# A change to a kernel

A Trainium2 kernel in raw Bass. Each change is traced through the code before it is run; then its result is given, and at the end why.

## The inputs

The reference program's inputs, by name, type and shape:

~~~text
L0_attn_x: float32 [2, 2048, 256]
L0_attn_ln1_w: float32 [256]
L0_attn_ln1_b: float32 [256]
L0_attn_q_w: float32 [64, 256]
L0_attn_q_b: float32 [64]
L0_attn_k_w: float32 [64, 256]
L0_attn_k_b: float32 [64]
L0_attn_v_w: float32 [256, 256]
L0_attn_v_b: float32 [256]
L0_attn_o_w: float32 [256, 256]
L0_attn_o_b: float32 [256]
L0_attn_ln2_w: float32 [256]
L0_attn_ln2_b: float32 [256]
L0_attn_f1_w: float32 [1024, 256]
L0_attn_f1_b: float32 [1024]
L0_attn_f2_w: float32 [256, 1024]
L0_attn_f2_b: float32 [256]
L0_ffn_gate_w: float32 [8, 256]
L0_ffn_w1: float32 [8, 1024, 256]
L0_ffn_b1: float32 [8, 1024]
L0_ffn_w2: float32 [8, 256, 1024]
L0_ffn_b2: float32 [8, 256]
L0_c: float32 [2, 256]
L0_wmod: float32 [256, 1536]
~~~

## The kernel

This version passes the check below. Parts that the changes do not touch are left out, as marked.

~~~python
from contextlib import ExitStack
import numpy as np
import concourse.bass as bass
from concourse import mybir
F32 = mybir.dt.float32
F32R = mybir.dt.float32r
BF16 = mybir.dt.bfloat16
I32 = mybir.dt.int32
U32 = mybir.dt.uint32
ALU = mybir.AluOpType
ACT = mybir.ActivationFunctionType
AX_X = mybir.AxisListType.X
# ... lines 13 to 19 stand in the diff
    B, N, D = x.shape
    KD = D // P
    H = f1.shape[-1]
    MH = H // P
    E = w1.shape[0]
    T = B * N
    TT = 2
    NT = B * TT
    GB = TT * P
    GW = NT * P
    NG = N // GB
    NF = wqk.shape[-1] // 2
    DV = D + 2
    META = D
    ROW = D + 8
    TR = 2 * P
# ... lines 36 to 38 left out
    with ExitStack() as ctx:
        def sb(name, shape, dt=F32):
            return ctx.enter_context(nc.sbuf_tensor(name, shape, dt))
# ... lines 42 to 58 left out
        FFN = 1
        raw_up = sb("raw_up", [P, KD, H])
        raw_down = sb("raw_down", [P, MH, D])
        gate_sb = sb("gate_sb", [P, KD, E])
        mod = sb("mod", [P, B, 6, D])
        SA, CA, GA, SB_, CB, GATE_B = range(6)
# ... lines 65 to 79 left out
        below = sb("below", [P, P], BF16)
        ones_bf = sb("ones_bf", [P, P], BF16)
        expert_id = sb("expert_id", [P, E])
        slot_base = sb("slot_base", [P, E])
        neg_half = sb("neg_half", [P, NT])
        xa = sb("xa", [P, NT, D])
        hob = sb("hob", [P, NT, D])
        xn1 = sb("xn1", [P, NT, D])
# ... lines 88 to 90 left out
        h3t = raw_up[:, 0, :].rearrange("p (k n) -> p k n", k=KD)
# ... lines 92 to 95 left out
        kt = sb("kt", [P, NT, P])
        val = sb("val", [P, NT, DV])
        state = sb("state", [P, B, DV])
        h2 = sb("h2", [P, NT, D])
        xn2 = sb("xn2", [P, NT, D])
        res = sb("res", [P, NT, D])
        x2 = sb("x2", [P, NT, D])
        h3 = sb("h3", [P, NT, ROW])
        act_hi = sb_marked("act_hi", [P, MH, GW], F32R)
        act_lo = sb_marked("act_lo", [P, MH, GW], F32R)
        RING = 4
# ... lines 107 to 112 stand in the diff
        logits = sb("logits", [P, NT, E])
        top = sb("top", [P, NT, 8])
        top_at = sb("top_at", [P, NT, 8], U32)
        gap = sb("gap", [P, NT])
        e2 = sb("e2", [P, NT])
        e2p1 = sb("e2p1", [P, NT])
        chosen = sb("chosen", [P, 2, NT, E])
        picked = sb("picked", [P, NT, E], BF16)
        totals = sb("totals", [P, NT, E])
        place = sb("place", [P, NT, E])
# ... lines 123 to 154 left out
        cvec = sb("cvec", [P, KD, B])
        csig = sb("csig", [P, KD, B])
        TP = [bank("tp0"), bank("tp1")]
# ... lines 158 to 164 stand in the diff
        def S(name):
            if name not in s:
                s[name] = sem(name)
            return s[name]
        for name in """ld_mod ld_vec ld_attn ld_ffn ld_first ld_rows consts mod_w mod_c silu_e silu_rep mod_mm mod_ready
                prep_vec wvo_mm wvo_raw_ready wprep ffn_bias ffn_bias_mm bias_ready first_hi first_set pool_step dve_step
                x_loaded xr_loaded x2_stored scattered
# ... lines 172 to 183 stand in the diff
            return src.rearrange("b (g t p) d -> b g p t d", t=TT, p=P)[b, g]
        def bc(ap, shape):
# ... lines 186 to 190 left out
        def _(sp):
            sp.dma_start(cvec[:], c).then_inc(s["ld_mod"], 16)
            sp.dma_start(wmod_raw[:], wmod.rearrange("(k p) n -> p k n", p=P)).then_inc(s["ld_mod"], 16)
            for b in range(B):
                sp.dma_start(xa[:, TT * b:TT * b + TT, :], group_of(x, b, 0)).then_inc(s["x_loaded"], 16)
# ... lines 196 to 265 left out
        def _(pe):
# ... lines 267 to 300 left out
            for k in range(KD):
                last = pe.matmul(YP[:, 0:D], rep[:, 6 + k, :], o_raw[:, k, :], start=False, stop=(k == KD - 1))
# ... lines 303 to 305 left out
            for m in range(MH):
                for k in range(KD):
                    last = pe.matmul(FF[0][:, m:m + 1], raw_up[:, k, P * m:P * m + P],
                                     vec[:, LN2B.start + k:LN2B.start + k + 1], start=(k == 0), stop=(k == KD - 1))
            last.then_inc(s["ffn_bias_mm"], 1)
            def transpose_group(src, banks, done):
                for k in range(KD):
                    for t in range(NT):
                        last = pe.transpose(banks[k][:, P * t:P * t + P], src[:, t, P * k:P * k + P], ident[:])
                    last.then_inc(s[done], 1)
            def t1(a):
                pe.wait_ge(s["xn1_ready"], a + 1)
                pe.wait_ge(s["h2_ready"], a)
                pe.wait_ge(s["state_ready"], a * B)
                transpose_group(xn1, TP, "t1_done")
            def t2(f):
# ... lines 322 to 331 stand in the diff
                product(AT[0][:], lambda k: (wqk_hi[:, k, :], wqk_lo[:, k, :]),
                        lambda k: (xt1_hi[:, k, :], xt1_lo[:, k, :]), KD).then_inc(s["qk_done"], 1)
            def route(g):
                pe.wait_ge(s["t3_copied"], g * KD + KD)
                pe.wait_ge(s["x2_ready"], g + 1)
                for t in range(NT):
                    for k in range(KD):
                        last = pe.matmul(YP[:, E * t:E * t + E], h3t[:, k, P * t:P * t + P], gate_sb[:, k, :],
                                         start=(k == 0), stop=(k == KD - 1))
                last.then_inc(s["gate_done"], 1)
            def values(a):
                for j in range(2):
                    for t in (2 * j, 2 * j + 1):
                        tok = slice(P * t, P * t + P)
                        last = product(AT[1 + j][:, D * (t % 2):D * (t % 2) + D],
                                       lambda k: (xt1_hi[:, k, tok], xt1_lo[:, k, tok]),
                                       lambda k: (wvo_hi[:, k, :], wvo_lo[:, k, :]), KD)
# ... lines 349 to 362 stand in the diff
                            pe.wait_ge(s["act_split"], f * MH + m + 1)
                        first, last = m == 0, m == MH - 1
                        dst = down_bank[t][:, 0:D]
                        pe.matmul(dst, act_hi[:, m, tok], down_hi[FFN][:, m, :], start=first, stop=False)
                        pe.matmul(dst, act_hi[:, m, tok], down_lo[FFN][:, m, :], start=False, stop=False)
                        done = pe.matmul(dst, act_lo[:, m, tok], down_hi[FFN][:, m, :], start=False, stop=last)
                    done.then_inc(s["ff2_done"], 1)
            def keys_back(a):
                pe.wait_ge(s["qk_ready"], a + 1)
                for t in range(NT):
                    last = pe.transpose(AT[0][:, P * t:P * t + P], kz[:, P * t:P * t + P], ident[:])
                last.then_inc(s["kt_done"], 1)
            def scores(a):
                for b in range(B):
                    pe.wait_ge(s["v_ready"], a * B + b + 1)
                    q0 = GB * b
# ... lines 379 to 390 stand in the diff
                for b, t, dst in ((0, 0, AT[0]), (0, 1, AT[1]), (1, 0, AT[2]), (1, 1, TP[0])):
                    pe.wait_ge(s["masked"], a * B + b + 1)
                    q0 = GB * b + P * t
                    pe.matmul(dst[:, 0:DV], probs[:, b, P * t:P * t + P], val[:, TT * b, :], start=True, stop=False)
                    if t:
                        pe.matmul(dst[:, 0:DV], probs[:, b, 2 * P:3 * P], val[:, TT * b + 1, :], start=False, stop=False)
                    pe.matmul(dst[:, 0:DV], qk[:, q0:q0 + P], state[:, b, :], start=False, stop=True) \
# ... lines 398 to 404 stand in the diff
                if A:
# ... lines 406 to 444 stand in the diff
            pe.wait_ge(s["wprep"], 8)
            pe.wait_ge(s["mod_ready"], 6)
            iteration(0, True, False, False)
# ... lines 448 to 453 left out
            pe.drain().then_inc(s["phase1_over"], 1)
            def rows_back(g):
                pe.wait_ge(s["rows_loaded"], g * 16 + 16)
                pe.wait_ge(s["rt_lo_done"], g)
                for k in range(KD):
                    for t in range(2):
                        last = pe.transpose(TP[0][:, TR * k + P * t:TR * k + P * t + P], rows[:, t, P * k:P * k + P], ident[:])
                last.then_inc(s["rt_done"], 1)
# ... lines 462 to 497 left out
        def _(act):
            steps = [0]
            def step(ins):
                steps[0] += 1
                ins.then_inc(s["act_step"], 1)
                act.wait_ge(s["act_step"], steps[0])
# ... lines 504 to 506 left out
            act.activation(csig[:], cvec[:], ACT.Exp, scale=-1.0).then_inc(s["silu_e"], 1)
            act.wait_ge(s["ld_vec"], 16 * 5)
            act.wait_ge(s["ld_ffn"], 16 * 6)
            for k in range(KD):
                act.activation(up_hi[FFN][:, k, :], raw_up[:, k, :], ACT.Identity,
                               scale=vec[:, LN2W.start + k:LN2W.start + k + 1]).then_inc(s["ffn_bias"], 1)
# ... lines 513 to 515 left out
            def head(hi, banks, done, sem_out, base):
                for k in range(KD):
                    act.wait_ge(s[done], base + k + 1)
                    act.activation(hi[:, k, :], banks[k][:], ACT.Copy).then_inc(s[sem_out], 1)
            def gelu(f, chunks):
                for m in chunks:
                    act.wait_ge(s["ff1_done"], f * MH + m + 1)
                    act.wait_ge(s["act_split"], f * MH + max(0, m - RING + 1))
# ... lines 524 to 544 stand in the diff
                if A:
                    act.wait_ge(s["kt_done"], i + 1)
                    act.wait_ge(s["kv_done"], i * B)
# ... lines 548 to 565 stand in the diff
            def rows_head(g):
                act.wait_ge(s["rt_done"], g + 1)
                act.activation(rt_hi, TP[0][:].rearrange("p (k n) -> p k n", k=KD), ACT.Copy) \
                    .then_inc(s["rt_hi_done"], 1)
            rows_head(1)
            with act.Fori(0, E // 2) as pair:
                for w in (0, 1):
# ... lines 573 to 575 left out
                    act.wait_ge(s["up_loaded"], e * 16 + 16)
                    act.activation(up_hi[1 - w][:], raw_up[:], ACT.Copy).then_inc(s["up_hi_ready"], 1)
                    act.wait_ge(s["relu_done"], first * MH)
# ... lines 579 to 581 left out
                    with act.Fori(0, tiles) as i:
                        g = first + i
                        act.wait_ge(s["l2_done"], g * 2)
                        for m in range(MH):
                            act.wait_ge(s["l1_done"], g * MH + m + 1)
                            act.wait_ge(s["r_split"], g * MH + max(0, m - RING + 1))
                            act.activation(r_ring[:, m % RING, :], up_bank[m % 4][:, 0:TR], ACT.Relu,
                                           bias=b1_cur[:, m:m + 1])
# ... lines 590 to 593 left out
        def _(dve):
            steps = [0]
            base = [0]
            def step(ins):
                steps[0] += 1
                ins.then_inc(s["dve_step"], 1)
            def settle():
                dve.wait_ge(s["dve_step"], base[0] + steps[0])
# ... lines 602 to 625 left out
            dve.wait_ge(s["ld_vec"], 16 * 5)
            for n, src in enumerate((LN1B, VB)):
# ... lines 628 to 637 stand in the diff
                alone(dve)
# ... lines 639 to 657 stand in the diff
                for b in range(B):
                    dve.wait_ge(s["mod_mm"], 2 * n + b + 1)
# ... lines 660 to 665 left out
                    src = bk[:, D * other:D * other + D]
                    dst = mod[:, b, 2 * n + other, :]
                    if n == 0:
                        V.tensor_scalar(dst, src, 1.0, None, ALU.add).then_inc(s["mod_ready"], 1)
                    else:
# ... lines 671 to 675 left out
                        if n == 2:
                            step(V.tensor_scalar(mod[:, b, CB, :], mod[:, b, CB, :], 1.0, None, ALU.add))
                        settle()
# ... lines 679 to 685 stand in the diff
                step(V.tensor_scalar(wqk_raw[:, k, :], wqk_raw[:, k, :], 1.0, None, ALU.mult)
                     if False else V.tensor_scalar(elu[:, P * k:P * k + P], wqk_raw[:, k, :],
                                                   vec[:, LN1W.start + k:LN1W.start + k + 1], None, ALU.mult))
# ... lines 689 to 692 left out
            V.tensor_tensor(wqk_lo[:], ewqk, wqk_hi[:].bitcast(F32), ALU.subtract).then_inc(s["wprep"], 1)
            dve.wait_ge(s["wvo_mm"], 1)
            V.tensor_copy(wvo_raw, FF[1][:].rearrange("p (k n) -> p k n", k=KD)).then_inc(s["wvo_raw_ready"], 1)
# ... lines 696 to 699 left out
            V.tensor_copy(wvo_hi[:], h2[:, 0:2, :]).then_inc(s["wprep"], 1)
# ... lines 701 to 722 left out
            V.tensor_tensor(f1b[:], f1b[:], FF[0][:, 0:MH], ALU.add).then_inc(s["bias_ready"], 1)
# ... lines 724 to 726 left out
            def rest(hi, lo, banks, hi_done, lo_done, n):
                for k in range(KD):
# ... lines 729 to 737 stand in the diff
                settle()
                V.tensor_copy(kz[0:NF, :], qk[NF:P, :]).then_inc(s["qk_ready"], 1)
            def values_out(a):
                dve.wait_ge(s["kv_done"], a * B)
                for b in range(B):
                    dve.wait_ge(s["v_done"], a * B + b + 1)
                    V.tensor_tensor(val[:, TT * b:TT * b + TT, 0:D], AT[1 + b][:].rearrange("p (t n) -> p t n", t=TT),
                                    bvo_bc[:, None, :].broadcast_to([P, TT, D]), ALU.add).then_inc(s["v_ready"], 1)
            def split_act(f, chunks):
                for m in chunks:
                    dve.wait_ge(s["gelu_done"], f * MH + m + 1)
                    V.tensor_tensor(act_lo[:, m, :], gelu_ring[:, m % RING, :], act_hi[:, m, :].bitcast(F32),
                                    ALU.subtract).then_inc(s["act_split"], 1)
            def best_two(g):
                dve.wait_ge(s["gate_done"], g + 1)
# ... lines 753 to 758 left out
                V.tensor_tensor(gap[:], top[:, :, 1], top[:, :, 0], ALU.subtract).then_inc(s["gap_ready"], 1)
# ... lines 760 to 765 left out
                step(V.tensor_scalar(token[:], token[:], float(GB), None, ALU.add))
                for c_ in range(2):
                    step(V.tensor_tensor(chosen[:, c_, :, :], expert_id[:, None, :].broadcast_to([P, NT, E]),
# ... lines 769 to 786 stand in the diff
                        step(V.tensor_tensor(place[:, t + 1:NT, :], place[:, t + 1:NT, :],
                                             totals[:, t:t + 1, :].broadcast_to([P, NT - 1 - t, E]), ALU.add))
                    step(V.tensor_tensor(next_slot[:], next_slot[:], totals[:, t, :], ALU.add))
# ... lines 790 to 794 left out
                V.tensor_copy(pos_u[:], pos[:]).then_inc(s["pos_ready"], 1)
            def mask(a):
                for b in range(B):
                    dve.wait_ge(s["s_done"], a * B + b + 1)
                    V.tensor_tensor(probs[:, b, :], AT[1 + b][:, 0:3 * P], causal[:], ALU.mult).then_inc(s["masked"], 1)
            def attended(a):
                dve.wait_ge(s["hob_ready"], a + 1)
                dve.wait_ge(s["res_ready"], a)
                for t, bk in enumerate((AT[0], AT[1], AT[2], TP[0])):
                    dve.wait_ge(s["av_done"], a * NT + t + 1)
                    step(V.tensor_scalar(rden[:, t:t + 1], bk[:, D:D + 1], ATTN_EPS, None, ALU.add))
                settle()
                step(V.reciprocal(rden[:], rden[:]))
                settle()
                for t, bk in enumerate((AT[0], AT[1], AT[2], TP[0])):
                    last = V.scalar_tensor_tensor(h2[:, t, :], bk[:, 0:D], rden[:, t:t + 1], hob[:, t, :],
                                                  ALU.mult, ALU.add)
# ... lines 812 to 822 stand in the diff
                for t in range(NT):
                    dve.wait_ge(s["ff2_done"], f * NT + t + 1)
                    V.tensor_tensor(x2[:, t, :], down_bank[t][:, 0:D], mod[:, t // TT, GA, :], ALU.mult) \
# ... lines 826 to 858 stand in the diff
                        .then_inc(s["first_set"], 1)
# ... lines 860 to 872 stand in the diff
            iteration(1, True, True, False, True)
            start = steps[0]
# ... lines 875 to 965 left out
        def _(pool):
# ... lines 967 to 969 left out
            def step(ins):
                steps[0] += 1
                ins.then_inc(s["pool_step"], 1)
            def settle():
                pool.wait_ge(s["pool_step"], base[0] + steps[0])
# ... lines 975 to 994 left out
            for t in range(2):
                G_.memset(pad_rows[:, t, META + 4:META + 5], float(T)).then_inc(s["pads_ready"], 1)
            step(G_.iota(skip_u[:], pattern=[[0, 1]], base=T, channel_multiplier=0))
# ... lines 998 to 1008 stand in the diff
                    step(G_.tensor_tensor(part, part, mod[:, b, one_plus:one_plus + 1, :].broadcast_to([P, TT, D]), ALU.mult))
                settle()
                for b in range(B):
                    part = dst[:, TT * b:TT * b + TT, 0:D]
                    last = G_.tensor_tensor(part, part, mod[:, b, shift:shift + 1, :].broadcast_to([P, TT, D]), ALU.add)
                last.then_inc(s[done], 1)
            def h_of(n):
                pool.wait_ge(s["xa_normed"], n + 1)
                modulate(xa, CA, SA, "h_ready")
            def h_plus_ob(n):
                pool.wait_ge(s["h2_ready"], n)
                pool.wait_ge(s["h_ready"], n + 1)
                G_.tensor_tensor(hob[:], xa[:], ob_bc[:, None, :].broadcast_to([P, NT, D]), ALU.add) \
# ... lines 1022 to 1035 stand in the diff
                settle()
                for b in range(B):
                    part = h2[:, TT * b:TT * b + TT, :]
                    step(G_.tensor_tensor(part, part, mod[:, b, GA:GA + 1, :].broadcast_to([P, TT, D]), ALU.mult))
                settle()
# ... lines 1041 to 1062 stand in the diff
            h_of(0)
            power(1, 0)
# ... lines 1065 to 1073 left out
            with pool.Fori(2, NG - 1) as i:
                base[0] = (i - 2) * POOL_ROUND
                iteration(i, True, True, True, True)
            assert steps[0] - start == POOL_ROUND, steps[0] - start
            base[0] = (NG - 4) * POOL_ROUND
            iteration(NG - 1, True, True, True, False)
            def load_up(e):
                G_.dma_start(raw_up[:], w1[e].rearrange("(k p) n -> p k n", p=P)).then_inc(s["up_loaded"], 16)
            def load_down(e):
                G_.dma_start(raw_down[:], w2[e].rearrange("(m p) n -> p m n", p=P)).then_inc(s["down_loaded"], 16)
            iteration(NG, False, True, True, False)
            pool.wait_ge(s["act_split"], NG * MH)
            load_down(1)
            pool.wait_ge(s["gate_done"], NG)
            load_up(1)
            iteration(NG + 1, False, False, True, False)
            pool.drain().then_inc(s["phase1_over"], 2)
            pool.wait_ge(s["phase1_over"], 5)
            pool.wait_ge(s["table_ready"], 1)
            pool.wait_ge(s["x2_stored"], 16 * B * NG)
            for t in range(2):
                G_.indirect_dma_start(out.rearrange("b n d -> (b n) d"),
                                      bass.IndirectOffsetOnAxis(ap=skip_u[:, 0:1], axis=0),
                                      pad_rows[:, t, 0:D], None, bounds_check=T - 1, oob_is_err=False,
                                      compute_op=ALU.add).then_inc(s["summed"], 16)
            pool.wait_ge(s["first_set"], 2)
            G_.memset(e2[:], 0.0).then_inc(s["down_ready"], 1)
            with pool.Fori(0, E // 2) as pair:
                for w in (0, 1):
# ... lines 1103 to 1105 left out
                    pool.wait_ge(s["down_loaded"], e * 16 + 16)
# ... lines 1107 to 1173 left out
~~~

## The check

Each version is built for the chip and then run in the instruction-level simulator with its race detector on. The run must end, and the outputs must be finite and agree with the reference within bounds. A version can fail by a data race, a semaphore race, a deadlock, NaN or inf, wrong values, a read of memory that it has not written, or a refusal by the build. The simulator fills memory that was never written with NaN and refuses most reads of bytes that still belong to an earlier tile.

## Change 1, to the kernel above

~~~diff
--- before.py
+++ after.py
@@ -13,7 +13,7 @@
 P = 128
 LN_EPS = 1e-5
 ATTN_EPS = 1e-6
-DVE_ROUND = 67
+DVE_ROUND = 69
 POOL_ROUND = 7
 def adaln_moe_program(nc, x, c, wmod, wqk, qk_b, ln1_w, ln1_b, v_w, v_b, o_w, o_b, ln2_w, ln2_b,
                       f1, f1_b, f2, f2_b, gate, w1, b1, w2, b2, out):
@@ -107,6 +107,8 @@
         gelu_ring = raw_down[:, :, :].rearrange("p (r m) d -> p r (m d)", r=RING)
         stats = sb("stats", [P, NT, 6])
         mv = [sb(f"mv{n}", [P, NT, 2]) for n in range(4)]
+        neg_mean = [None] + [sb(f"neg_mean{n}", [P, NT]) for n in (1, 2)]
+        shift = [None] + [sb(f"shift{n}", [P, NT]) for n in (1, 2)]
         ve = [sb(f"ve{n}", [P, NT]) for n in range(4)]
         rstd = [sb(f"rstd{n}", [P, NT]) for n in range(4)]
         rden = sb("rden", [P, NT])
@@ -158,7 +160,8 @@
         AT = [bank("at0"), bank("at1"), bank("at2")]
         FF = [bank("ff0"), bank("ff1")]
         YP = bank("yp")
-        down_bank = [YP, FF[0], FF[1], YP]
+        down_bank = [FF[0], FF[1], YP, AT[0]]
+        carry_bank = [TP[1], YP]
         up_bank = [FF[0], FF[1], AT[0], AT[1]]
         y_bank = [YP, AT[2]]
         s = {}
@@ -172,12 +175,17 @@
                 t1_done t2_done t3_done qk_done v_done kt_done s_done av_done kv_done ff1_done ff2_done
                 gate_done rank_done t1_hi t2_hi t3_copied elu_exp gate_exp gelu_done kt_copied
                 t1_lo t2_lo ve_ready rstd_ready xa_normed h_ready hob_ready xn1_ready elu_min qk_ready
-                v_ready act_split gap_ready picked_ready pos_ready masked h2_ready state_ready xn2_ready
-                ff2_read x2_ready h3_normed h3_ready res_ready phase1_over
+                v_ready act_split gap_ready picked_ready pos_ready weights_ready masked h2_ready state_ready xn2_ready
+                ff2_read x2_ready h3_ready res_ready phase1_over
                 table_ready padded rows_loaded up_loaded down_loaded up_hi_ready up_ready down_hi_ready down_ready rt_done l1_done l2_done relu_done rt_hi_done
                 r_split rt_lo_done meta_read y_ready summed b2_loaded gb_ready pads_ready act_step
-                passed ve1_ready ve2_ready ve3_ready rs1_ready rs2_ready rs3_ready""".split():
+                passed ve1_ready ve2_ready ve3_ready rs1_ready rs2_ready rs3_ready shift1_ready shift2_ready""".split():
             S(name)
+        NORM_A, NORM_1, NORM_2, NORM_B = range(4)
+        VE = ["ve_ready", "ve1_ready", "ve2_ready", "ve3_ready"]
+        RS = ["rstd_ready", "rs1_ready", "rs2_ready", "rs3_ready"]
+        SHIFTED = [None, "shift1_ready", "shift2_ready"]
+        NORMED = [None, "xn1_ready", "xn2_ready"]
         def alone(eng):
             eng.sem_inc(s["passed"], 1)
         def group_of(src, b, g):
@@ -322,10 +330,14 @@
                 pe.wait_ge(s["xn2_ready"], f + 1)
                 pe.wait_ge(s["h2_ready"], f + 1)
                 transpose_group(xn2, [AT[1], AT[2]], "t2_done")
-            def t3(g):
+            def t3(g, A):
                 pe.wait_ge(s["h3_ready"], g + 1)
-                pe.wait_ge(s["gelu_done"], g * MH + MH)
-                transpose_group(h3, FF, "t3_done")
+                if A:
+                    pe.wait_ge(s["t1_lo"], (g + 3) * KD)
+                else:
+                    pe.wait_ge(s["h2_ready"], NG)
+                    pe.wait_ge(s["state_ready"], NG * B)
+                transpose_group(h3, TP, "t3_done")
             def queries_keys(a):
                 pe.wait_ge(s["t1_hi"], a * KD + KD)
                 pe.wait_ge(s["t1_lo"], a * KD + KD)
@@ -349,14 +361,17 @@
                     last.then_inc(s["v_done"], 1)
             def ffn_up(f, chunks):
                 for m in chunks:
-                    pe.wait_ge(s["gelu_done"], f * MH + max(0, m - 1))
+                    if m < 2:
+                        pe.wait_ge(s["x2_ready"], f)
+                    else:
+                        pe.wait_ge(s["gelu_done"], f * MH + m - 1)
                     hid = slice(P * m, P * m + P)
                     product(FF[m % 2][:], lambda k: (up_hi[FFN][:, k, hid], up_lo[FFN][:, k, hid]),
                             lambda k: (xt2_hi[:, k, :], xt2_lo[:, k, :]), KD).then_inc(s["ff1_done"], 1)
             def ffn_down(f, tiles):
                 for t in tiles:
-                    if t == NT - 1:
-                        pe.wait_ge(s["ff2_read"], f * NT + 1)
+                    if t < 2:
+                        pe.wait_ge(s["gelu_done"], f * MH + MH - 1 + t)
                     tok = slice(P * t, P * t + P)
                     for m in range(MH):
                         if t == 0:
@@ -379,12 +394,11 @@
                     pe.matmul(AT[1 + b][:, 0:GB], kz[:, q0:q0 + P], qk[:, q0:q0 + GB], start=True, stop=True)
                     pe.matmul(AT[1 + b][:, GB:GB + P], kz[:, q0 + P:q0 + GB], qk[:, q0 + P:q0 + GB],
                               start=True, stop=True).then_inc(s["s_done"], 1)
-            def ranks(g, groups_attended):
+            def ranks(g):
                 pe.wait_ge(s["picked_ready"], g + 1)
-                pe.wait_ge(s["state_ready"], groups_attended * B)
                 flat_picked = picked[:, :, :].rearrange("p t e -> p (t e)")
-                pe.matmul(TP[1][:, 0:NT * E], below[:], flat_picked, start=True, stop=True)
-                pe.matmul(TP[1][:, NT * E:2 * NT * E], ones_bf[:], flat_picked, start=True, stop=True) \
+                pe.matmul(YP[:, 2 * NT * E:3 * NT * E], below[:], flat_picked, start=True, stop=True)
+                pe.matmul(YP[:, 3 * NT * E:4 * NT * E], ones_bf[:], flat_picked, start=True, stop=True) \
                     .then_inc(s["rank_done"], 1)
             def attend(a):
                 pe.wait_ge(s["kt_copied"], a + 1)
@@ -398,7 +412,7 @@
                         .then_inc(s["av_done"], 1)
             def carry(a, b):
                 for t in range(TT):
-                    last = pe.matmul(TP[1][:, 0:DV], kt[:, TT * b + t, :], val[:, TT * b + t, :],
+                    last = pe.matmul(carry_bank[b][:, 0:DV], kt[:, TT * b + t, :], val[:, TT * b + t, :],
                                      start=(t == 0), stop=(t == TT - 1))
                 last.then_inc(s["kv_done"], 1)
             def iteration(i, A, F, G):
@@ -406,39 +420,51 @@
                     t1(i)
                 if F:
                     t2(i - 1)
+                if A:
+                    if G:
+                        pe.wait_ge(s["x2_ready"], i - 1)
+                    queries_keys(i)
+                if F:
+                    pe.wait_ge(s["t2_hi"], (i - 1) * KD + KD)
+                    pe.wait_ge(s["t2_lo"], (i - 1) * KD + KD)
+                if A:
+                    values(i)
+                if F:
+                    ffn_up(i - 1, range(0, 2))
+                if A:
+                    keys_back(i)
+                    scores(i)
+                if F:
+                    ffn_up(i - 1, range(2, 5))
                 if G:
-                    t3(i - 2)
-                if A:
-                    queries_keys(i)
+                    t3(i - 2, A)
+                if F:
+                    ffn_up(i - 1, range(5, 6))
                 if G:
                     route(i - 2)
-                if F:
-                    pe.wait_ge(s["t2_hi"], (i - 1) * KD + KD)
-                    pe.wait_ge(s["t2_lo"], (i - 1) * KD + KD)
-                if A:
-                    values(i)
-                if F:
-                    ffn_up(i - 1, range(0, 2))
-                if A:
-                    keys_back(i)
-                    scores(i)
-                if F:
-                    ffn_up(i - 1, range(2, 5))
+                if A:
+                    attend(i)
+                if F:
+                    ffn_up(i - 1, range(6, 7))
                 if G:
-                    ranks(i - 2, i if A else NG)
-                if F:
-                    ffn_up(i - 1, range(5, 8))
-                if A:
-                    attend(i)
+                    ranks(i - 2)
+                if F:
+                    ffn_up(i - 1, range(7, 8))
+                if A:
+                    carry(i, 0)
+                if F:
+                    ffn_down(i - 1, (0,))
+                if A:
                     if G:
                         pe.wait_ge(s["pos_ready"], i - 1)
-                    carry(i, 0)
-                if F:
-                    ffn_down(i - 1, (0, 1))
-                if A:
-                    pe.wait_ge(s["state_ready"], i * B + 1)
                     carry(i, 1)
                 if F:
+                    ffn_down(i - 1, (1,))
+                    if A:
+                        pe.wait_ge(s["state_ready"], i * B + B)
+                        pe.wait_ge(s["h2_ready"], i + 1)
+                    elif G:
+                        pe.wait_ge(s["pos_ready"], i - 1)
                     ffn_down(i - 1, (2, 3))
             pe.wait_ge(s["state_ready"], 0)
             pe.wait_ge(s["consts"], 1)
@@ -524,21 +550,28 @@
                     act.activation(gelu_ring[:, m % RING, :], FF[m % 2][:], ACT.Gelu, bias=f1b[:, m:m + 1])
                     act.activation(act_hi[:, m, :], FF[m % 2][:], ACT.Gelu, bias=f1b[:, m:m + 1]) \
                         .then_inc(s["gelu_done"], 1)
-            def iteration(i, A, F, G):
+            def normed(kind, n, src, dst, done):
+                act.wait_ge(s[SHIFTED[kind]], n + 1)
+                for t in range(NT):
+                    last = act.activation(dst[:, t, :], src[:, t, :], ACT.Identity, bias=shift[kind][:, t:t + 1],
+                                          scale=rstd[kind][:, t:t + 1])
+                last.then_inc(s[done], 1)
+            def norm_h(n):
+                act.wait_ge(s["t1_done"], n * KD)
+                normed(1, n, xa, xn1, "xn1_ready")
+            def norm_2(a):
+                act.wait_ge(s["t2_done"], a * KD)
+                normed(2, a, h2, xn2, "xn2_ready")
+            def iteration(i, A, F, G, NEXT):
                 if A:
                     act.wait_ge(s["v_done"], i * 2)
                     head(xt1_hi, TP, "t1_done", "t1_hi", i * KD)
                 if F:
                     act.wait_ge(s["ff1_done"], (i - 1) * MH)
                     head(xt2_hi, [AT[1], AT[2]], "t2_done", "t2_hi", (i - 1) * KD)
-                if G:
-                    head(h3t, FF, "t3_done", "t3_copied", (i - 2) * KD)
                 if A:
                     act.wait_ge(s["elu_min"], i + 1)
                     act.activation(elu[:], elu[:], ACT.Exp).then_inc(s["elu_exp"], 1)
-                if G:
-                    act.wait_ge(s["gap_ready"], i - 1)
-                    act.activation(e2[:], gap[:], ACT.Exp).then_inc(s["gate_exp"], 1)
                 if F:
                     act.wait_ge(s["ff2_done"], (i - 1) * NT)
                     gelu(i - 1, range(0, 2))
@@ -548,18 +581,33 @@
                     act.activation(kt[:], AT[0][:].rearrange("p (t n) -> p t n", t=NT), ACT.Copy) \
                         .then_inc(s["kt_copied"], 1)
                 if F:
-                    gelu(i - 1, range(2, 8))
+                    gelu(i - 1, range(2, 5))
+                if G:
+                    head(h3t, TP, "t3_done", "t3_copied", (i - 2) * KD)
+                if F:
+                    gelu(i - 1, range(5, 7))
+                if NEXT:
+                    norm_h(i + 1)
+                if F:
+                    gelu(i - 1, range(7, 8))
+                if A:
+                    norm_2(i)
+                if G:
+                    act.wait_ge(s["gap_ready"], i - 1)
+                    act.activation(e2[:], gap[:], ACT.Exp).then_inc(s["gate_exp"], 1)
+            norm_h(0)
             act.wait_ge(s["bias_ready"], 8)
             act.wait_ge(s["wprep"], 8)
-            iteration(0, True, False, False)
-            iteration(1, True, True, False)
-            with act.Fori(2, NG) as i:
-                iteration(i, True, True, True)
-            iteration(NG, False, True, True)
+            iteration(0, True, False, False, True)
+            iteration(1, True, True, False, True)
+            with act.Fori(2, NG - 1) as i:
+                iteration(i, True, True, True, True)
+            iteration(NG - 1, True, True, True, False)
+            iteration(NG, False, True, True, False)
             act.wait_ge(s["ld_first"], 32)
             act.activation(up_hi[0][:], first_up[:], ACT.Copy).then_inc(s["first_hi"], 1)
             act.activation(down_hi[0][:], first_down[:], ACT.Copy).then_inc(s["first_hi"], 1)
-            iteration(NG + 1, False, False, True)
+            iteration(NG + 1, False, False, True, False)
             act.drain().then_inc(s["phase1_over"], 1)
             act.wait_ge(s["table_ready"], 1)
             act.wait_ge(s["phase1_over"], 5)
@@ -628,10 +676,7 @@
                 for k in range(KD):
                     V.tensor_scalar(rep[:, 4 + 2 * n + k, :], ones[:], vec[:, src.start + k:src.start + k + 1], None,
                                     ALU.mult).then_inc(s["prep_vec"], 1)
-            NORM_A, NORM_1, NORM_2, NORM_B = range(4)
-            VE = ["ve_ready", "ve1_ready", "ve2_ready", "ve3_ready"]
-            RS = ["rstd_ready", "rs1_ready", "rs2_ready", "rs3_ready"]
-            def norm(kind, n, src, dst, done):
+            def norm_stats(kind, src):
                 for t in range(NT):
                     step(V.bn_stats(stats[:, t, :], src[:, t, 0:D]))
                 settle()
@@ -639,19 +684,42 @@
                 for t in range(NT):
                     step(V.bn_aggr(mv[kind][:, t, :], stats[:, t, :]))
                 settle()
+                if kind in (NORM_1, NORM_2):
+                    V.tensor_scalar(neg_mean[kind][:], mv[kind][:, :, 0], -1.0, None, ALU.mult).then_inc(s[VE[kind]], 1)
                 V.tensor_scalar(ve[kind][:], mv[kind][:, :, 1], LN_EPS, None, ALU.add).then_inc(s[VE[kind]], 1)
-                dve.wait_ge(s[RS[kind]], n + 1)
+            def stats_x(n):
+                dve.wait_ge(s["x_loaded"], n * 32 + 32)
+                norm_stats(NORM_A, xa)
+            def norm_x(n):
+                dve.wait_ge(s["rstd_ready"], n + 1)
                 for t in range(NT):
-                    last = V.tensor_scalar(dst[:, t, 0:D], src[:, t, 0:D], mv[kind][:, t, 0:1],
-                                           rstd[kind][:, t:t + 1], ALU.subtract, ALU.mult)
-                last.then_inc(s[done], 1)
-            def norm_x(n):
-                dve.wait_ge(s["x_loaded"], n * 32 + 32)
-                norm(NORM_A, n, xa, xa, "xa_normed")
-            def norm_h(n):
+                    last = V.tensor_scalar(xa[:, t, :], xa[:, t, :], mv[NORM_A][:, t, 0:1], rstd[NORM_A][:, t:t + 1],
+                                           ALU.subtract, ALU.mult)
+                last.then_inc(s["xa_normed"], 1)
+            def stats_h(n):
                 dve.wait_ge(s["h_ready"], n + 1)
-                dve.wait_ge(s["t1_done"], n * KD)
-                norm(NORM_1, n, xa, xn1, "xn1_ready")
+                dve.wait_ge(s["shift1_ready"], n)
+                norm_stats(NORM_1, xa)
+            def stats_2(a):
+                dve.wait_ge(s["h2_ready"], a + 1)
+                dve.wait_ge(s["shift2_ready"], a)
+                norm_stats(NORM_2, h2)
+            def stats_x2(g):
+                dve.wait_ge(s["x2_ready"], g + 1)
+                norm_stats(NORM_B, x2)
+            def norm_x2(g):
+                dve.wait_ge(s["t3_done"], g * KD)
+                dve.wait_ge(s["scattered"], g * (32 * NT))
+                for t in range(NT):
+                    step(V.scalar_tensor_tensor(h3[:, t, 0:D], x2[:, t, :], mv[NORM_B][:, t, 0:1],
+                                                mod[:, t // TT, CB, :], ALU.subtract, ALU.mult))
+                dve.wait_ge(s["rs3_ready"], g + 1)
+                settle()
+                for t in range(NT):
+                    last = V.scalar_tensor_tensor(h3[:, t, 0:D], h3[:, t, 0:D], rstd[NORM_B][:, t:t + 1],
+                                                  mod[:, t // TT, SB_, :], ALU.mult, ALU.add)
+                last.then_inc(s["h3_ready"], 1)
+            stats_x(0)
             norm_x(0)
             where = [TP[0], TP[1], AT[0], AT[1], AT[2], FF[0]]
             for n in range(3):
@@ -679,7 +747,7 @@
                         V.scalar_tensor_tensor(dst, dst, 0.25, b2_cur[:], ALU.max, ALU.mult) \
                             .then_inc(s["mod_ready"], 1)
                         dve.wait_ge(s["mod_ready"], 2 * n + b + 1)
-            norm_h(0)
+            stats_h(0)
             dve.wait_ge(s["ld_attn"], 16 * 5)
             dve.wait_ge(s["ld_vec"], 16 * 5)
             for k in range(KD):
@@ -729,9 +797,10 @@
                     dve.wait_ge(s[hi_done], n * KD + k + 1)
                     V.tensor_tensor(lo[:, k, :], banks[k][:], hi[:, k, :].bitcast(F32), ALU.subtract) \
                         .then_inc(s[lo_done], 1)
-            def elu_plus_one(a):
+            def elu_min(a):
                 dve.wait_ge(s["qk_done"], a + 1)
                 V.tensor_scalar(elu[:], AT[0][:], qkb[:, 0:1], 0.0, ALU.add, ALU.min).then_inc(s["elu_min"], 1)
+            def elu_max(a):
                 dve.wait_ge(s["elu_exp"], a + 1)
                 dve.wait_ge(s["av_done"], a * NT)
                 step(V.scalar_tensor_tensor(qk[:], AT[0][:], qkb[:, 1:2], elu[:], ALU.add, ALU.max))
@@ -769,18 +838,19 @@
                                          h3[:, :, META + c_:META + c_ + 1].broadcast_to([P, NT, E]), ALU.is_equal))
                 settle()
                 V.tensor_tensor(picked[:], chosen[:, 0], chosen[:, 1], ALU.add).then_inc(s["picked_ready"], 1)
+            def gate_weights(g):
                 dve.wait_ge(s["gate_exp"], g + 1)
                 step(V.tensor_scalar(e2p1[:], e2[:], 1.0, None, ALU.add))
                 settle()
                 step(V.reciprocal(e2p1[:], e2p1[:]))
                 settle()
-                step(V.tensor_copy(h3[:, :, META + 2], e2p1[:]))
-                step(V.tensor_tensor(h3[:, :, META + 3], e2p1[:], e2[:], ALU.mult))
+                V.tensor_copy(h3[:, :, META + 2], e2p1[:]).then_inc(s["weights_ready"], 1)
+                V.tensor_tensor(h3[:, :, META + 3], e2p1[:], e2[:], ALU.mult).then_inc(s["weights_ready"], 1)
             def slots_of(g):
                 dve.wait_ge(s["rank_done"], g + 1)
-                step(V.tensor_tensor(place[:], TP[1][:, 0:NT * E].rearrange("p (t e) -> p t e", t=NT),
+                step(V.tensor_tensor(place[:], YP[:, 2 * NT * E:3 * NT * E].rearrange("p (t e) -> p t e", t=NT),
                                      next_slot[:, None, :].broadcast_to([P, NT, E]), ALU.add))
-                step(V.tensor_copy(totals[:], TP[1][:, NT * E:2 * NT * E].rearrange("p (t e) -> p t e", t=NT)))
+                step(V.tensor_copy(totals[:], YP[:, 3 * NT * E:4 * NT * E].rearrange("p (t e) -> p t e", t=NT)))
                 settle()
                 for t in range(NT):
                     if t < NT - 1:
@@ -812,11 +882,7 @@
                 last.then_inc(s["h2_ready"], 1)
             def carry_state(a, b):
                 dve.wait_ge(s["kv_done"], a * B + b + 1)
-                V.tensor_tensor(state[:, b, :], state[:, b, :], TP[1][:, 0:DV], ALU.add).then_inc(s["state_ready"], 1)
-            def norm_2(a):
-                dve.wait_ge(s["h2_ready"], a + 1)
-                dve.wait_ge(s["t2_done"], a * KD)
-                norm(NORM_2, a, h2, xn2, "xn2_ready")
+                V.tensor_tensor(state[:, b, :], state[:, b, :], carry_bank[b][:, 0:DV], ALU.add).then_inc(s["state_ready"], 1)
             def ffn_out(f):
                 dve.wait_ge(s["x2_stored"], f * 32)
                 dve.wait_ge(s["res_ready"], f + 1)
@@ -826,33 +892,44 @@
                         .then_inc(s["ff2_read"], 1)
                 dve.wait_ge(s["ff2_read"], f * NT + NT)
                 V.tensor_tensor(x2[:], x2[:], res[:], ALU.add).then_inc(s["x2_ready"], 1)
-                dve.wait_ge(s["x2_ready"], f + 1)
-                dve.wait_ge(s["t3_done"], f * KD)
-                dve.wait_ge(s["scattered"], f * (32 * NT))
-                norm(NORM_B, f, x2, h3, "h3_normed")
             def iteration(i, A, F, G, NEXT):
                 if A:
                     rest(xt1_hi, xt1_lo, TP, "t1_hi", "t1_lo", i)
                 if F:
                     rest(xt2_hi, xt2_lo, [AT[1], AT[2]], "t2_hi", "t2_lo", i - 1)
                 if A:
-                    elu_plus_one(i)
+                    elu_min(i)
+                if G:
+                    stats_x2(i - 2)
+                if A:
+                    elu_max(i)
+                    values_out(i)
+                if G:
+                    norm_x2(i - 2)
+                if F:
+                    split_act(i - 1, range(0, 2))
+                if A:
+                    mask(i)
+                if NEXT:
+                    stats_x(i + 1)
+                if F:
+                    split_act(i - 1, range(2, 3))
+                if NEXT:
+                    norm_x(i + 1)
+                if F:
+                    split_act(i - 1, range(3, 5))
                 if G:
                     best_two(i - 2)
-                if A:
-                    values_out(i)
+                if F:
+                    split_act(i - 1, range(5, 6))
                 if NEXT:
-                    norm_x(i + 1)
-                if F:
-                    split_act(i - 1, range(0, 2))
-                if A:
-                    mask(i)
-                if F:
-                    split_act(i - 1, range(2, 5))
+                    stats_h(i + 1)
                 if G:
                     slots_of(i - 2)
-                if F:
-                    split_act(i - 1, range(5, 8))
+                if A:
+                    attended(i)
+                if F:
+                    split_act(i - 1, range(6, 8))
                 if F and not A:
                     dve.wait_ge(s["first_hi"], 1)
                     V.tensor_tensor(up_lo[0][:], first_up[:], up_hi[0][:].bitcast(F32), ALU.subtract) \
@@ -860,13 +937,12 @@
                     dve.wait_ge(s["first_hi"], 2)
                     V.tensor_tensor(down_lo[0][:], first_down[:], down_hi[0][:].bitcast(F32), ALU.subtract) \
                         .then_inc(s["first_set"], 1)
-                if NEXT:
-                    norm_h(i + 1)
-                if A:
-                    attended(i)
+                if A:
                     carry_state(i, 0)
+                    stats_2(i)
                     carry_state(i, 1)
-                    norm_2(i)
+                if G:
+                    gate_weights(i - 2)
                 if F:
                     ffn_out(i - 1)
             iteration(0, True, False, False, True)
@@ -998,11 +1074,17 @@
             settle()
             G_.memset(e2[:], 0.0).then_inc(s["pads_ready"], 1)
             pool.drain().then_inc(s["consts"], 1)
-            VE = ["ve_ready", "ve1_ready", "ve2_ready", "ve3_ready"]
-            RS = ["rstd_ready", "rs1_ready", "rs2_ready", "rs3_ready"]
             def power(kind, n):
-                pool.wait_ge(s[VE[kind]], n + 1)
-                G_.tensor_tensor(rstd[kind][:], ve[kind][:], neg_half[:], ALU.pow).then_inc(s[RS[kind]], 1)
+                if kind in (NORM_1, NORM_2):
+                    pool.wait_ge(s[NORMED[kind]], n)
+                    pool.wait_ge(s[VE[kind]], n * 2 + 2)
+                    step(G_.tensor_tensor(rstd[kind][:], ve[kind][:], neg_half[:], ALU.pow))
+                    settle()
+                    G_.tensor_tensor(shift[kind][:], neg_mean[kind][:], rstd[kind][:], ALU.mult) \
+                        .then_inc(s[SHIFTED[kind]], 1)
+                else:
+                    pool.wait_ge(s[VE[kind]], n + 1)
+                    G_.tensor_tensor(rstd[kind][:], ve[kind][:], neg_half[:], ALU.pow).then_inc(s[RS[kind]], 1)
             def modulate(dst, one_plus, shift, done):
                 for b in range(B):
                     part = dst[:, TT * b:TT * b + TT, 0:D]
@@ -1022,14 +1104,12 @@
                     .then_inc(s["hob_ready"], 1)
             def scatter(g):
                 pool.wait_ge(s["pos_ready"], g + 1)
+                pool.wait_ge(s["weights_ready"], g * 2 + 2)
                 alone(pool)
                 for t in range(NT):
                     for c_ in range(2):
                         G_.indirect_dma_start(slots, bass.IndirectOffsetOnAxis(ap=pos_u[:, c_ * NT + t:c_ * NT + t + 1], axis=0),
                                               h3[:, t, :], None).then_inc(s["scattered"], 16)
-            def h3_of(f):
-                pool.wait_ge(s["h3_normed"], f + 1)
-                modulate(h3, CB, SB_, "h3_ready")
             def residual(a):
                 pool.wait_ge(s["xn2_ready"], a + 1)
                 step(G_.tensor_tensor(h2[:], h2[:], f2b_bc[:, None, :].broadcast_to([P, NT, D]), ALU.add))
@@ -1041,22 +1121,20 @@
                 pool.wait_ge(s["xr_loaded"], a * 32 + 32)
                 G_.tensor_tensor(res[:], res[:], h2[:], ALU.add).then_inc(s["res_ready"], 1)
             def iteration(i, A, F, G, NEXT):
+                if F:
+                    residual(i - 1)
+                if G:
+                    power(NORM_B, i - 2)
                 if NEXT:
-                    power(0, i + 1)
+                    power(NORM_A, i + 1)
                     h_of(i + 1)
+                    power(NORM_1, i + 1)
+                if A:
+                    power(NORM_2, i)
+                if NEXT:
+                    h_plus_ob(i + 1)
                 if G:
                     scatter(i - 2)
-                if NEXT:
-                    power(1, i + 1)
-                if A:
-                    power(2, i)
-                if NEXT:
-                    h_plus_ob(i + 1)
-                if F:
-                    power(3, i - 1)
-                    h3_of(i - 1)
-                if A:
-                    residual(i)
             pool.wait_ge(s["dve_step"], 7)
             power(0, 0)
             pool.wait_ge(s["mod_ready"], 2)
~~~

### Trace

1. The diff, in order.
- DVE_ROUND goes from 67 to 69.
- Tiles neg_mean1/2 and shift1/2 are added, each [P,4] fp32.
- down_bank becomes FF0, FF1, YP, AT0; carry_bank is TP1, YP.
- Semaphores weights_ready and shift1/2_ready are added, h3_normed goes, and VE/RS/NORM names are hoisted.
- PE: t3 moves to TP with new waits; ffn_up and ffn_down waits change; ranks goes to YP columns 2·NT·E to 4·NT·E; carry uses two banks; the iteration is reordered.
- ACT: applies norms 1 and 2 into xn1 and xn2, and copies h3t from TP.
- DVE: norms split into statistics and application; norm_x2 replaces Pool's h3_of; gate_weights is split off.
- Pool: power forms shift; residual moves one iteration later; scatter goes last.

2. Counters. DVE: the four norms keep 4·(4+4)=32 steps; norm_x2 adds 4 `step(V.scalar_tensor_tensor(...))`; gate_weights turns 2 steps into weights_ready increments. 67+4−2=69 agrees. Pool before: h_of 2, h3_of 2, residual 1+2, giving 7. Now: h_of 2, residual 3, power(1) 1, power(2) 1, again 7. Both constants hold.

3. FF banks. Do the first two chunks overwrite FF while ffn_out reads it? `pe.wait_ge(s["x2_ready"], f)`: at f=0 trivial, at f=5 five ffn_outs are done, and x2_ready comes after all ff2_read. Chunk m=2 needs gelu_done f·8+1, so FF0 was read. ffn_down t=0 needs f·8+7 (chunk 6, FF0), t=1 f·8+8 (chunk 7, FF1). Each bank is free when written.

4. YP. Iteration i writes logits, ranks, carry b=1, down tile 2.
- route waits `x2_ready` i−1, so tile 2 of ffn_out(i−2) is read; carry_state(i−1,1) is covered by `state_ready` i·B in t1, or NG·B in t3 without A.
- ranks waits picked_ready, later on DVE than the logits work.
- carry(i,1) waits pos_ready i−1, after slots_of settled both YP reads.
- Tile 2 waits state_ready i·B+B, or pos_ready at iteration NG.

At i=0 carry writes YP, which the prologue also used. carry needs v_ready, masked and kt_copied from iteration 0 of DVE and ACT, hence after their prologues; GpSimd cannot read PSUM. The first trip closes as well. A start=True in ranks clears only written-bits, not the logits data, as the Trainium skill's PSUM page states, and no group is open there.

5. TP banks. t3(i−2) waits t1_lo (g+3)·KD=(i+1)·KD, so rest(i) has read both. Without A, h2_ready NG and state_ready NG·B cover the attended tile and the last carry. Does attend overwrite TP0 before ACT copied it? route precedes attend and waits `t3_copied` g·KD+KD. TP1 for carry(i,0) has the same cover. Next t1 waits h2_ready and state_ready.

6. AT0. Tile 3 is written after h2_ready i+1, so attended read AT0. The next queries_keys, under G, waits x2_ready i−1; at i=1 no down tile exists yet, at i=2 it demands 1. t2 uses only AT1 and AT2 under h2_ready.

7. New scalar tiles. DVE writes neg_mean and ve, two increments; Pool waits `n * 2 + 2`: 2, 4, up to 2·NG. DVE's rewrite waits shift1_ready n, so Pool's last read is over. Pool's rewrite of rstd and shift waits xn1_ready n, so ACT's reads are over. Between pow and multiply Pool settles. GpSimd operands are all SBUF. ACT Identity takes [P,1] fp32 bias and scale: scale·x−mean·scale is the norm. `modulate`'s parameter `shift` hides the list only inside it. Every read has a writer.

8. SBUF data. ACT's norm_h reads xa after shift1_ready, which follows h_ready through stats_h. xn1 is rewritten after t1_done n·KD. xn2 likewise with t2_done. residual(i−1) alters h2 only after xn2_ready i, and attended(i) waits res_ready i. The SP reload of xa and res stands in left-out lines; names and meanings of xn1_ready, hob_ready and x2_ready stay the same.

9. h3. norm_x2 computes (x2−mean)·mod[CB], settles, then ·rstd+mod[SB_]; CB already holds the added 1. Writes wait t3_done g·KD and scattered g·128, eight scatters of 16 per group. Is the scatter possible before the weights? It waits pos_ready and weights_ready 2g+2, so both weight columns are there. e2 for the next group is written after gap_ready, later in DVE order than gate_weights' read; gap is rewritten only after gate_exp was waited on.

10. Deadlock, middle trip i=5.
- DVE reaches norm_x2(3): Pool needs residual(4), wanting xn2_ready 5 from ACT iteration 4, then power B(3). Pool's preceding scatter(2) needs weights from DVE iteration 4. Met.
- best_two(3) needs route, which needs h3t from ACT after gelu 4, and ffn_up 5 needing five gelus less one. gelu 4 needs one split. Met.
- norm_h(6) on ACT precedes gelu 7: it needs stats_h after split 5, and gelu 5 is earlier. h_of(6) follows norm_x. Met.
- slots_of(3) needs ranks, after attend and ffn_up 6, which needs five gelus. Then attended, splits 6 and 7: gelu 7 needs four splits, already made.
- ffn_down(0) gets the eight splits; carry_state(0), stats_2; Pool power(2) follows power(1); norm_2 follows gelu 7; then gap's exp, gate_weights.
- carry(5,1) waits pos_ready 4, done; tiles 2 and 3 get state_ready 12 and h2_ready 6; ffn_out ends the trip. No cycle.

11. Ends. At i=NG, ACT finishes its iteration without norm_2, then issues first_hi, on which DVE waits; ACT's last wait there is gap_ready NG−1 from best_two, before that DVE wait. Pool runs residual(NG−1) since F holds. At NG+1 only G runs: stats_x2(NG−1), t3, route, ranks, scatter. At the start, norm_h(0) needs stats_h(0), which DVE issues before its weight preparation, and Pool's power(1,0), after h_of(0). No increment is missing.

12. Weighing. Space grows by four 16-byte tiles. The riskiest new access is carry(i,1) into YP, shared with logits, ranks and down tiles; `pe.wait_ge(s["pos_ready"], i - 1)` and the state_ready waits close it. No printed line leaves a fault, so the forecast is that the version passes; residual risk lies in left-out SP lines and a left-out use of h3_normed.

Verdict before the run: it passes the check (chance of passing: 83 in 100).

### Result

The version deadlocked.

~~~text
DeadlockException: Deadlock detected!
simulate(): machine quiescent with 8 timeline(s) still parked — deadlock:
  Core 0: DVE waits for PL, PL waits for PE, PE waits for DVE.
  The program has branches, so an instruction said to be still to come may never run.
  Core 0: DVE is stuck at I-3273 (EventSemaphore, just before kernel.py:719): rs3_ready (Sem202) is 7 and must be >= 8. PL I-3986 (TensorTensor, kernel.py:1087) would add 1, but comes 1 instruction after I-3984, where PL is stuck.
  Core 0: PL is stuck at I-3984 (DMACopy, kernel.py:1159): gate_done (Sem139) is 7 and must be >= 8. PE I-1299 (Matmult, kernel.py:351) would add 1, but comes 17 instructions after I-1281, where PE is stuck.
  Core 0: PE is stuck at I-1281 (EventSemaphore, just before kernel.py:322): h3_ready (Sem170) is 7 and must be >= 8. DVE I-3277 (TensorScalarPtr, kernel.py:719) would add 1, but comes 4 instructions after I-3273, where DVE is stuck.
  Core 0: ACT is stuck at I-2034 (Activation, kernel.py:545): t3_done (Sem130) is 14 and must be >= 15. PE I-1285 (Matmult, kernel.py:322) would add 1, but comes 4 instructions after I-1281, where PE is stuck; 1 more instruction would add to it.
  Core 0: SP is stuck at I-151 (EventSemaphore, just before kernel.py:248): table_ready (Sem173) is 0 and must be >= 1. DVE I-3355 (TensorCopy, kernel.py:975) would add 1, but comes 52 instructions after I-3273, where DVE is stuck.
~~~

## Trying a fix

With NG = 8, DVE waits in `norm_x2(7)` for rs3_ready 8, having 7. Pool's `power(NORM_B, 7)` would add it, but Pool is parked one instruction earlier, at the DMA of `load_up(1)`, on gate_done 8. PE adds that in `route(7)`, yet sits in `t3(7, False)` on h3_ready 8, which only the rest of `norm_x2(7)` adds. ACT's t3_done and SP's table_ready waits merely follow. The change moved the last norm's power from Pool's iteration NG (`power(3, i-1)`) to iteration NG + 1 through `power(NORM_B, i - 2)`, behind the unchanged gate_done wait. A repair must let Pool run that power first. The protection must stay, since `h3t` lies in `raw_up`; moving wait and load together behind iteration NG + 1 keeps both it and the new order.

~~~diff
--- before.py
+++ after.py
@@ -1163,7 +1163,7 @@
             pool.wait_ge(s["act_split"], NG * MH)
             load_down(1)
+            iteration(NG + 1, False, False, True, False)
             pool.wait_ge(s["gate_done"], NG)
             load_up(1)
-            iteration(NG + 1, False, False, True, False)
             pool.drain().then_inc(s["phase1_over"], 2)
             pool.wait_ge(s["phase1_over"], 5)
~~~

Pool's last `power(NORM_B, NG - 1)` then needs only DVE's ve3_ready, so h3_ready, t3, the h3t copy, route and gate_done follow. `scatter` needs pos_ready and weights_ready, neither of which needs expert 1's load. No count or space changes, and the load still precedes Pool's drain and the expert loop. The remaining risk is a race or a wait in the last round or the expert phase that the deadlock hid, partly in left-out lines; passing looks likely. Chance of passing: 87 in 100.

The patched version passed the check.

The run confirms that the cycle is gone and that the last group and the expert loop finish in the simulator; the patched version was not run on a chip. The patch cures the fault but adds more order than needed: `load_up(1)` now also stands behind `scatter`'s waits for pos_ready and weights_ready, so its possible overlap with that tail is given up. Placing wait and load between the last `power` and `scatter` would need less order.

## Why change 1 failed

The rule comes from the code and the message: a queue cannot pass a wait whose increment depends on a later instruction of that same queue. Before the change, the `if F` branch of Pool's iteration NG issued the last variance power ahead of the wait, so the wait could be met. A chip would hang too; the Trainium skill's page on debugging hangs names unsatisfiable semaphore waits as a cause.

The trace in hindsight. Step 11 failed. It went from "Pool runs residual(NG−1) since F holds" straight to "At NG+1 only G runs" and closed with "No increment is missing." It looked for missing increments, but not at where they stand on Pool's queue. The unchanged lines `pool.wait_ge(s["gate_done"], NG)` and `load_up(1)`, printed between the two last Pool iterations, were never visited.

Step 1 noticed that `residual` had moved one iteration later, but no step noted that `power` for NORM_B had also moved, from `i - 1` to `i - 2`. Writing out Pool's tail would have shown it: power(NORM_B, 6) at NG, then the wait for 8, then power(NORM_B, 7).

Step 10 tested a middle trip only, where no such wait stands, so its "No cycle" holds for that trip alone. Step 12's "No printed line leaves a fault" is false, and its residual risk was placed on left-out lines. The step counts 69 and 7 stand, and the patched version passed with them unchanged.

To carry over. When a change moves work to a later iteration of a software pipeline, write out that engine's peeled last iterations with the unchanged waits between them. Check that each wait's increment does not depend on the work now queued behind it.
